# A change to a kernel

A Trainium2 kernel in raw Bass. Each change is traced through the code before it is run; then its result is given, and at the end why.

## The inputs

From the reference program:

~~~python
kernel_name = 'mk_seq_preln_d1_jaxref_r4_ef20d3'
_drawn_inputs = setup_inputs
def setup_inputs(seed: int=0):
    np.random.seed(seed)
    _w = jnp.asarray
    def _L0_attn_setup():
        import jax, jax.numpy as jnp
        import numpy as np
        B, L, DM, ED, N, R, K = (2, 256, 256, 512, 16, 64, 4)
        key = jax.random.key(seed)
        ks = jax.random.split(key, 8)
        s = 0.02
        x = jax.random.normal(ks[0], (B, L, DM), jnp.float32)
        in_proj_w = jax.random.normal(ks[1], (2 * ED, DM), jnp.float32) * s
        conv_w = jax.random.normal(ks[2], (ED, 1, K), jnp.float32) * 0.3
        x_proj_w = jax.random.normal(ks[3], (R + 2 * N, ED), jnp.float32) * s
        dt_proj_w = jax.random.normal(ks[4], (ED, R), jnp.float32) * R ** (-0.5)
        dt_proj_b = jax.random.uniform(ks[5], (ED,), jnp.float32, minval=-4.6, maxval=-2.3)
        A_log = jnp.log(jnp.tile(jnp.arange(1, N + 1, dtype=jnp.float32), (ED, 1)))
        D = jnp.ones((ED,), jnp.float32)
        out_proj_w = jax.random.normal(ks[6], (DM, ED), jnp.float32) * s
        return dict(x=x, in_proj_w=in_proj_w, conv_w=conv_w, x_proj_w=x_proj_w, dt_proj_w=dt_proj_w, dt_proj_b=dt_proj_b, A_log=A_log, D=D, out_proj_w=out_proj_w)
    _L0_attn_in = _L0_attn_setup()
    def _L0_ffn_setup():
        import jax, jax.numpy as jnp
        import numpy as np
        D_MODEL = 256
        EXPERT_DIM = 128
        N_EXPERTS = 8
        TOP_K = 2
        def _sq_relu(h):
            return jnp.square(jax.nn.relu(h))
        key = jax.random.key(seed)
        ks = jax.random.split(key, 6)
        s = 0.02
        x = jax.random.normal(ks[0], (2, 512, D_MODEL), dtype=jnp.float32)
        Ws1 = jax.random.normal(ks[1], (D_MODEL, EXPERT_DIM), dtype=jnp.float32) * s
        Ws2 = jax.random.normal(ks[2], (EXPERT_DIM, D_MODEL), dtype=jnp.float32) * s
        W1 = jax.random.normal(ks[3], (N_EXPERTS, D_MODEL, EXPERT_DIM), dtype=jnp.float32) * s
        W2 = jax.random.normal(ks[4], (N_EXPERTS, EXPERT_DIM, D_MODEL), dtype=jnp.float32) * s
        Wr = jax.random.normal(ks[5], (D_MODEL, N_EXPERTS), dtype=jnp.float32) * s
        return {'x': x, 'Ws1': Ws1, 'Ws2': Ws2, 'W1': W1, 'W2': W2, 'Wr': Wr}
    _L0_ffn_in = _L0_ffn_setup()
    _d = {'L0_attn_x': _L0_attn_in['x'], 'L0_attn_in_proj_w': _L0_attn_in['in_proj_w'], 'L0_attn_conv_w': _L0_attn_in['conv_w'], 'L0_attn_x_proj_w': _L0_attn_in['x_proj_w'], 'L0_attn_dt_proj_w': _L0_attn_in['dt_proj_w'], 'L0_attn_dt_proj_b': _L0_attn_in['dt_proj_b'], 'L0_attn_A_log': _L0_attn_in['A_log'], 'L0_attn_D': _L0_attn_in['D'], 'L0_attn_out_proj_w': _L0_attn_in['out_proj_w'], 'L0_ffn_Ws1': _L0_ffn_in['Ws1'], 'L0_ffn_Ws2': _L0_ffn_in['Ws2'], 'L0_ffn_W1': _L0_ffn_in['W1'], 'L0_ffn_W2': _L0_ffn_in['W2'], 'L0_ffn_Wr': _L0_ffn_in['Wr']}
    _x0 = _d['L0_attn_x']
    _d['L0_attn_x'] = jax.random.normal(jax.random.fold_in(jax.random.key(seed), 1), (8, 1024, 256), dtype=_x0.dtype)
    del _x0
    return _d
def setup_inputs(seed=0):
    import zlib
    import numpy as np
    out = dict(_drawn_inputs(seed))
    spreads = {'L0_attn_D': (1.0, 0.2)}
    factors = {}
    for name, (base, spread) in spreads.items():
        noise = np.random.default_rng([zlib.crc32(name.encode()), seed]).standard_normal(out[name].shape)
        drawn = base * np.exp(spread * noise) if base else spread * noise
        out[name] = jnp.asarray(drawn.astype(out[name].dtype))
    for name, factor in factors.items():
        out[name] = (out[name] * factor).astype(out[name].dtype)
    return out
~~~

## The kernel

This version passes the check below. Parts that the changes do not touch are left out, as marked.

~~~python
from contextlib import ExitStack
import concourse.bass as bass
from concourse import mybir
F32 = mybir.dt.float32
I32 = mybir.dt.int32
ALU = mybir.AluOpType
ACT = mybir.ActivationFunctionType
P = 128
# ... lines 9 to 21 stand in the diff
        for s in range(steps):
            for stage, off, i in places.get(s, ()):
                if 0 <= c + off < n_chunks and (stage, c + off, i) not in at:
                    at[stage, c + off, i] = len(at)
    return at
def mamba_moe(nc, x, in_wT, conv_w, x_wT, dt_wT, dt_b, A_log, D, out_wT, Ws1, Ws2, W1, W2, Wr, out):
    NB, L, DM = x.shape
    ED = out_wT.shape[0]
    N = A_log.shape[1]
    K = conv_w.shape[2]
    R = dt_wT.shape[0]
    F = Ws1.shape[1]
    NE = Wr.shape[1]
    G = ED // P
    KD = DM // P
    TB = CH // P
    HV = L // CH
    NQ = NB * HV
    FX = R + 2 * N
# ... lines 41 to 44 left out
    NP = N // Q
    S = G * NP
    NR = N // RT
    QC = G * NR
    DR, HR, XR, BR, UR = 6, 5, 6, 8, 2
    assert HV == 2 and KD == 2 and FX == 96 and N == 16 and F == P and G == 4 and S == 32
    x_v = x.rearrange("b (h t p) d -> (b h) p t d", h=HV, p=P)
# ... lines 52 to 59 stand in the diff
        def sb(name, shape, dt=F32):
            return ctx.enter_context(nc.sbuf_tensor(name, shape, dt))
        def pb(name, cols=512):
            return ctx.enter_context(nc.psum_tensor(name, [P, cols], F32))
        def sem(name):
            return ctx.enter_context(nc.semaphore(name))
# ... lines 66 to 75 left out
        ident = sb("ident", [P, P])
# ... lines 77 to 82 left out
        xt = sb("xt", [P, TB, DM])
        st = sb("st", [P, TB, 6])
        mv = sb("mv", [P, TB, 2])
        ve = sb("ve", [P, TB])
        rstd = sb("rstd", [P, TB])
        neg = sb("neg", [P, TB])
        shift = sb("shift", [P, TB])
        xnT = [sb(f"xnT{i}", [P, KD, CH]) for i in range(2)]
        xp = sb("xp", [P, G, K - 1 + CH])
        xc = sb("xc", [P, XR, CH])
        gate = [sb(f"gate{i}", [P, TB, ED]) for i in range(2)]
        dbc = sb("dbc", [FX + 1, CH])
# ... lines 95 to 110 left out
        x2n = sb("x2n", [P, TB, DM])
        x2T = sb("x2T", [P, KD, CH])
        h_tok = x2n[:, :, :].rearrange("p t d -> p (t d)")[:, 0:CH].rearrange("p (t f) -> p t f", t=TB)
        hT = x2n[:, :, :].rearrange("p t d -> p (t d)")[:, CH:2 * CH]
# ... lines 115 to 117 left out
        is_top = sb("is_top", [P, NQ, TB, NE])
        den = sb("den", [P, NQ, TB])
        prob = sb("prob", [P, NQ, TB, NE])
        any_p = sb("any_p", [P, 1])
        flag = sb("flag", [1, 1], I32)
# ... lines 123 to 128 stand in the diff
            return PB, b_use[stage, c, i], s_pb, s_pb_out
        s_win, s_wt, s_x, s_xr = sem("s_win"), sem("s_wt"), sem("s_x"), sem("s_xr")
        s_cst, s_cb, s_x2o, s_out = sem("s_cst"), sem("s_cb"), sem("s_x2o"), sem("s_out")
        s_const, s_ident, s_aneg, s_mask, s_wdt = (sem("s_const"), sem("s_ident"), sem("s_aneg"), sem("s_mask"),
                                                   sem("s_wdt"))
        s_da, s_bx, s_scan, s_hl, s_y0, s_hc, s_y, s_gm = (sem("s_da"), sem("s_bx"), sem("s_scan"), sem("s_hl"),
                                                           sem("s_y0"), sem("s_hc"), sem("s_y"), sem("s_gm"))
        s_pa, s_pa_out, s_pb, s_pb_out = sem("s_pa"), sem("s_pa_out"), sem("s_pb"), sem("s_pb_out")
        s_st, s_mv, s_ve, s_rs, s_neg, s_sh, s_xn = (sem("s_st"), sem("s_mv"), sem("s_ve"), sem("s_rs"),
                                                     sem("s_neg"), sem("s_sh"), sem("s_xn"))
        s_halo, s_xp, s_tap, s_xc, s_gate, s_abs, s_ex, s_ln, s_u, s_xcd, s_bd = (
            sem("s_halo"), sem("s_xp"), sem("s_tap"), sem("s_xc"), sem("s_gate"), sem("s_abs"), sem("s_ex"), sem("s_ln"), sem("s_u"),
            sem("s_xcd"), sem("s_bd"))
        s_res, s_st2, s_mv2, s_ve2, s_rs2, s_neg2, s_sh2, s_xn2 = (
            sem("s_res"), sem("s_st2"), sem("s_mv2"), sem("s_ve2"), sem("s_rs2"), sem("s_neg2"), sem("s_sh2"),
            sem("s_xn2"))
        s_max, s_ist, s_gap, s_ge, s_den, s_prob, s_relu, s_h = (
            sem("s_max"), sem("s_ist"), sem("s_gap"), sem("s_ge"), sem("s_den"), sem("s_prob"), sem("s_relu"),
            sem("s_h"))
        s_any, s_flag = sem("s_any"), sem("s_flag")
        r_w, r_x, r_acc, r_h, r_re, r_sq, r_y, r_add, r_out = (
            sem("r_w"), sem("r_x"), sem("r_acc"), sem("r_h"), sem("r_re"), sem("r_sq"), sem("r_y"), sem("r_add"),
            sem("r_out"))
        def pe_bx(e, m):
# ... lines 153 to 155 left out
            if p == 0:
                _, n, _, out = bank_of("ut", c, g)
# ... lines 158 to 160 left out
            for j in range(J):
                for q in range(RT):
                    rows = slice(q * KT, (q + 1) * KT)
                    mm = e.matmul(BX[:, q * CH + j * P:q * CH + (j + 1) * P], uT[rows, g, j, :],
                                  bd[rows, (NR * c + p) % BR, j, :, :].rearrange("p t n -> p (t n)"), start=True,
                                  stop=True, tile_position=(q * KT, 0))
            mm.then_inc(s_bx, 1)
        def pe_skip(e, c, g):
# ... lines 169 to 171 left out
            for t in range(TB):
                mm = e.matmul(Y[m % 2][:, t * P:(t + 1) * P], xc[:, m % XR, t * P:(t + 1) * P], ident[:, :],
                              is_transpose=True, start=(t == 0), stop=False, skip_group_check=True)
            mm.then_inc(s_y0, 1)
        def pe_sum(e, k):
            c, i = divmod(k, S)
            g, p = divmod(i, NP)
            e.wait_ge(s_hc, k + 1)
            for q in range(Q):
                for t in range(TB):
                    mm = e.matmul(Y[(G * c + g) % 2][:, t * P:(t + 1) * P], hs[:, k % HR, q, t * P:(t + 1) * P],
                                  ident[:, :], is_transpose=True, start=False,
# ... lines 184 to 196 stand in the diff
            mm.then_inc(s_pa, 1)
        def pe_z(e, c, t):
            bank, n, done, out = bank_of("z", c, t)
            e.wait_ge(out, n)
            for kk in range(KD):
                mm = e.matmul(bank[:, :], xnT[c % 2][:, kk, t * P:(t + 1) * P], w_in[:, kk, ED:2 * ED], start=(kk == 0),
                              stop=(kk == KD - 1))
            mm.then_inc(done, 1)
        def pe_dbc(e, c, part):
            if part == 0:
                e.wait_ge(s_pa_out, a_use["dbc", c, 0])
            for g in (2 * part, 2 * part + 1):
                e.wait_ge(s_xc, G * c + g + 1)
                mm = e.matmul(PA[0:FX, :], w_x[:, g, :], xc[:, (G * c + g) % XR, :], start=(g == 0), stop=(g == G - 1))
            if part:
                mm.then_inc(s_pa, 1)
        def pe_bt(e, c):
            e.wait_ge(s_pa_out, max(a_use["bt", c, 0], a_use["dbc", c, 0] + 1))
            for j in range(J):
                mm = e.transpose(PA[:, j * FX:(j + 1) * FX], dbc[0:FX, j * P:(j + 1) * P], ident[0:FX, 0:FX])
            mm.then_inc(s_pa, 1)
        def pe_dt(e, c, g):
            bank, n, done, out = bank_of("dt", c, g)
            e.wait_ge(out, n)
            e.wait_ge(s_pa_out, a_use["dbc", c, 0] + 1)
            e.matmul(bank[:, :], w_dt[:, g * P:(g + 1) * P],
                     dbc[:, :].rearrange("f (j q t) -> f q j t", j=J, q=RT), start=True, stop=True).then_inc(done, 1)
        def pe_ut(e, c, g):
            bank, n, done, out = bank_of("ut", c, g)
            e.wait_ge(out, n)
            e.wait_ge(s_u, G * c + g + 1)
            for j in range(J):
                mm = e.transpose(bank[:, j * P:(j + 1) * P], u[:, (G * c + g) % UR, j * P:(j + 1) * P], ident[:, :])
            mm.then_inc(done, 1)
        def pe_yt(e, c, g):
            bank, n, done, out = bank_of("yt", c, g)
            e.wait_ge(out, n)
            e.wait_ge(s_gm, G * c + g + 1)
# ... lines 235 to 249 stand in the diff
            e.wait_ge(s_xn2, c + 1)
            for t in range(TB):
                mm = e.transpose(PB[:, t * P:(t + 1) * P], x2n[:, t, kk * P:(kk + 1) * P], ident[:, :])
            mm.then_inc(s_pb, 1)
        def pe_hidden(e, c, kk):
            e.wait_ge(s_pb_out, max(b_use["hl", c, kk], b_use["otr", c, 1] + 1))
            for t2 in range(2):
                t = 2 * kk + t2
                for k2 in range(KD):
                    mm = e.matmul(PB[:, t2 * (F + NE):(t2 + 1) * (F + NE)], x2T[:, k2, t * P:(t + 1) * P], w_hr[:, k2, :],
                                  start=(k2 == 0), stop=(k2 == KD - 1))
            mm.then_inc(s_pb, 1)
        def pe_htr(e, c):
            e.wait_ge(s_pb_out, b_use["ht", c, 0])
            e.wait_ge(s_relu, 2 * (c + 1))
            for t in range(TB):
                mm = e.transpose(PB[:, t * P:(t + 1) * P], h_tok[:, t, :], ident[:, :])
            mm.then_inc(s_pb, 1)
        def pe_shared(e, c, kk):
            bank, n, done, out = bank_of("o", c, kk)
            e.wait_ge(out, n)
            e.wait_ge(s_pb_out, b_use["ht", c, 0] + 1)
            for t2 in range(2):
                t = 2 * kk + t2
                mm = e.matmul(bank[:, t2 * DM:(t2 + 1) * DM], hT[:, t * P:(t + 1) * P], w_s2[:, :], start=True,
                              stop=True)
            mm.then_inc(done, 1)
        def tensor(e):
            e.wait_ge(s_ident, 1)
            pe_trc(e, 0, 0)
            pe_trc(e, 0, 1)
            e.wait_ge(s_win, 16)
# ... lines 282 to 287 stand in the diff
                        if s == 7:
                            pe_z(e, c + 1, 0)
                        if c == -1 and s == 16:
                            e.wait_ge(s_wt, 16 * 10)
                            e.wait_ge(s_wdt, 2)
                            e.wait_ge(s_const, 7)
                        if s in (16, 18):
                            pe_dbc(e, c + 1, s // 2 - 8)
                        if s == 20:
                            pe_bt(e, c + 1)
                            pe_dt(e, c + 1, 0)
                        if s == 24:
# ... lines 300 to 309 stand in the diff
                        if s == 5:
                            pe_ut(e, c, 1)
                        if s == 6:
# ... lines 313 to 323 stand in the diff
                            pe_yt(e, c, 2)
                    if on(c - 1):
                        if s == 4:
# ... lines 327 to 332 stand in the diff
                            pe_otr(e, c - 1, s - 22)
                        if s in (24, 26):
                            pe_hidden(e, c - 1, s // 2 - 12)
                        if s == 28:
                            pe_htr(e, c - 1)
# ... lines 338 to 345 stand in the diff
                        pe_z(e, c + 1, 1)
                    if s % 2 and 0 <= k + 1 < S * NQ:
                        pe_bx(e, (k + 1) // 2)
            e.wait_ge(s_any, 1)
            e.matmul(PA[0:1, 0:1], any_p[:, :], ones[:, :], start=True, stop=True).then_inc(s_any, 1)
        def act_exp(e, k):
            c, i = divmod(k, S)
            g, p = divmod(i, NP)
            e.wait_ge(s_scan, max(0, Q * (k - DR + 1)))
            if p == 0:
                _, n, _, out = bank_of("dt", c, g)
                e.wait_ge(out, n + 1)
            for q in range(Q):
                n = Q * p + q
                e.activation(da[:, k % DR, q, :], delta[:, g, :], ACT.Exp,
                             scale=a_neg[:, g, n:n + 1]).then_inc(s_da, 1)
# ... lines 362 to 374 stand in the diff
                e.wait_ge(s_pa_out, a_use["xp", c - 1, G - 1] + 1)
            if c % HV == 0:
                e.activation(xp[:, :, 0:K - 1], halo0[:, :, :], ACT.Copy).then_inc(s_halo, 1)
            else:
                e.activation(xp[:, :, 0:K - 1], xp[:, :, CH:CH + K - 1], ACT.Copy).then_inc(s_halo, 1)
        def act_xp(e, c, g):
            e.wait_ge(s_halo, c + 1)
            e.wait_ge(s_pa, a_use["xp", c, g] + 1)
            e.activation(xp[:, g, K - 1:], PA[:, :], ACT.Copy).then_inc(s_xp, 1)
            e.wait_ge(s_xp, G * c + g + 1)
            e.activation(PA[:, :], PA[:, :], ACT.Copy, scale=w_conv[:, g, K - 1:K]).then_inc(s_tap, 1)
        def act_z(e, c, t):
            bank, n, done, out = bank_of("z", c, t)
            e.wait_ge(done, n + 1)
            if t == 0 and c >= 2:
                e.wait_ge(s_pb, b_use["yt", c - 2, G - 1] + 1)
            e.activation(gate[c % 2][:, t, :], bank[:, :], ACT.Copy).then_inc(out, 1)
        def act_silu_x(e, c):
            e.wait_ge(s_pa_out, a_use["xp", c, G - 1] + 1)
# ... lines 394 to 397 left out
        def act_silu_z(e, c):
            e.wait_ge(s_pb_out, b_use["z", c, 1] + 1)
            e.wait_ge(s_pa_out, a_use["z", c, TB - 1] + 1)
            e.activation(gate[c % 2][:, :, :], gate[c % 2][:, :, :], ACT.Silu).then_inc(s_gate, 1)
            e.preload_act_table_set(EXPS)
        def act_dbc(e, c):
            e.wait_ge(s_pa, a_use["dbc", c, 0] + 1)
            if on(c - 1):
                e.wait_ge(s_pa, a_use["bt", c - 1, 0] + 1)
                e.wait_ge(s_pb, b_use["dt", c - 1, G - 1] + 1)
                e.wait_ge(s_cst, 16 * RT * c)
            e.activation(dbc[0:FX, :].rearrange("f (j q t) -> f q j t", j=J, q=RT),
                         PA[0:FX, :].rearrange("f (q j t) -> f q j t", j=J, q=RT), ACT.Copy).then_inc(s_pa_out, 1)
        def act_softplus(e, c, g):
            m = G * c + g
            v = u[:, m % UR, :]
            bank, n, done, _ = bank_of("dt", c, g)
            e.wait_ge(done, n + 1)
            if m >= UR:
                _, n, done, _ = bank_of("ut", *divmod(m - UR, G))
                e.wait_ge(done, n + 1)
            e.activation(v, bank[:, :], ACT.Abs).then_inc(s_abs, 1)
            e.wait_ge(s_abs, m + 1)
            e.activation(v, v, ACT.Exp, scale=-1.0).then_inc(s_ex, 1)
            e.wait_ge(s_ex, m + 1)
            e.activation(v, v, ACT.Ln, bias=1.0).then_inc(s_ln, 1)
        def act_skip(e, c, g):
            m = G * c + g
            e.wait_ge(s_u, m + 1)
            e.wait_ge(s_pa, a_use["dbc", c, 0] + 1)
            v = xc[:, m % XR, :]
            e.activation(v, v, ACT.Copy, scale=d_skip[:, g:g + 1]).then_inc(s_xcd, 1)
        def act_ut(e, c, g):
            bank, n, done, out = bank_of("ut", c, g)
            e.wait_ge(done, n + 1)
            e.wait_ge(s_bx, max(0, QC * (c - 1) + NR * (g + 1)))
            e.activation(uT[:, g, :, :], bank[:, :].rearrange("p (j e) -> p j e", j=J), ACT.Copy).then_inc(out, 1)
        def act_yt(e, c, g):
            bank, n, done, out = bank_of("yt", c, g)
            e.wait_ge(done, n + 1)
            if on(c - 1):
                e.wait_ge(s_pb, b_use["res", c - 1, 1] + 1)
            e.activation(ygT[:, g, :], bank[:, :], ACT.Copy).then_inc(out, 1)
        def act_norm2(e, c):
            e.wait_ge(s_sh2, c + 1)
            e.wait_ge(s_res, 2 * (c + 1))
            if on(c - 1):
                e.wait_ge(s_pa, a_use["o", c - 1, 1] + 1)
            for t in range(TB):
                ins = e.activation(x2n[:, t, :], x1[:, t, :], ACT.Identity, bias=shift2[:, t:t + 1],
                                   scale=rstd2[:, t:t + 1])
            ins.then_inc(s_xn2, 1)
        def act_otr(e, c, kk):
            e.wait_ge(s_pb, b_use["otr", c, kk] + 1)
            if on(c - 1):
                e.wait_ge(s_pb, b_use["hl", c - 1, 1] + 1)
                e.wait_ge(s_x2o, 16 * c)
            e.activation(x2T[:, kk, :], PB[:, :], ACT.Copy).then_inc(s_pb_out, 1)
        def act_gap(e, c):
# ... lines 457 to 459 left out
            e.activation(den[:, c, :], gap_e[:, :], ACT.Identity, bias=1.0).then_inc(s_den, 1)
        def act_hidden(e, c, kk):
            e.wait_ge(s_pb, b_use["hl", c, kk] + 1)
# ... lines 463 to 465 left out
        def act_htr(e, c):
            e.wait_ge(s_pb, b_use["ht", c, 0] + 1)
            e.activation(hT, PB[:, :], ACT.Square).then_inc(s_pb_out, 1)
        def scalar(e):
            e.preload_act_table_set(EXPS)
            e.wait_ge(s_ident, 1)
            act_norm(e, 0)
            act_trc(e, 0, 0)
            act_trc(e, 0, 1)
            e.wait_ge(s_wt, 16 * 10)
            e.activation(a_neg[:, :, :], a_log[:, :, :], ACT.Exp).then_inc(s_aneg, 1)
            e.wait_ge(s_aneg, 1)
            e.activation(a_neg[:, :, :], a_neg[:, :, :], ACT.Copy, scale=-1.0).then_inc(s_aneg, 1)
            e.wait_ge(s_aneg, 2)
            for c in range(-1, NQ + 2):
                for s in range(S):
                    k = S * c + s
# ... lines 483 to 486 left out
                            act_xp(e, c + 1, s // 4)
                        if s == 20:
                            act_softplus(e, c + 1, 0)
                        if s == 30:
                            act_softplus(e, c + 1, 1)
# ... lines 492 to 498 stand in the diff
                    if on(c + 1):
                        if s == 7:
                            act_z(e, c + 1, 0)
                        if s == 14:
                            act_silu_x(e, c + 1)
                        if s == 19:
                            act_dbc(e, c + 1)
                        if s == 24:
# ... lines 507 to 515 stand in the diff
                        if s == 5:
                            act_ut(e, c, 1)
                            act_skip(e, c, 1)
                        if s == 9:
                            act_ut(e, c, 2)
                        if s == 12:
                            act_skip(e, c, 2)
# ... lines 523 to 529 stand in the diff
                            act_yt(e, c, 2)
                    if on(c - 1):
                        if s == 4:
                            act_yt(e, c - 1, 3)
                        if s == 20:
                            act_norm2(e, c - 1)
                        if s in (22, 23):
                            act_otr(e, c - 1, s - 22)
                        if s in (24, 26):
                            act_hidden(e, c - 1, s // 2 - 12)
                        if s == 28:
                            act_htr(e, c - 1)
                        if s == 30:
# ... lines 543 to 552 stand in the diff
            h = c % HV
            e.wait_ge(s_bx, k // 2 + 1)
            e.wait_ge(s_y, max(0, k - HR + 1))
            if h:
                e.wait_ge(s_hl, S * (c // HV) + i + 1)
            for q in range(Q):
                n = Q * p + q
                e.wait_ge(s_da, Q * k + q + 1)
                e.tensor_tensor_scan(hs[:, k % HR, q, :], da[:, k % DR, q, :],
                                     BX[:, :].rearrange("p (t n) -> p n t", n=RT)[:, n % RT, :],
                                     hlast[:, g, n:n + 1] if h else 0.0, ALU.mult, ALU.add).then_inc(s_scan, 1)
# ... lines 564 to 570 stand in the diff
            e.wait_ge(s_neg, c)
            for t in range(TB):
                e.bn_aggr(mv[:, t, :], st[:, t, :]).then_inc(s_mv, 1)
        def dve_tap(e, c, g, kk):
            m = G * c + g
# ... lines 576 to 580 left out
            if kk < K - 2:
                e.scalar_tensor_tensor(out=PA[:, :], in0=xp[:, g, kk:kk + CH], scalar=w_conv[:, g, kk:kk + 1],
                                       in1=PA[:, :], op0=ALU.mult, op1=ALU.add).then_inc(s_tap, 1)
            else:
                e.wait_ge(s_y0, max(0, m - XR + 1))
                e.scalar_tensor_tensor(out=xc[:, m % XR, :], in0=xp[:, g, kk:kk + CH], scalar=w_conv[:, g, kk:kk + 1],
                                       in1=PA[:, :], op0=ALU.mult, op1=ALU.add).then_inc(s_pa_out, 1)
        def dve_stats2(e, c, kk):
            e.wait_ge(s_res, 2 * c + kk + 1)
            for t in (2 * kk, 2 * kk + 1):
                e.bn_stats(st2[:, t, :], x1[:, t, :]).then_inc(s_st2, 1)
# ... lines 592 to 596 left out
        def dve_delta(e, c, g):
            m = G * c + g
            e.wait_ge(s_ln, m + 1)
            if c:
                e.wait_ge(s_da, Q * (S * (c - 1) + NP * (g + 1)))
                e.wait_ge(s_u, m - G + 1)
            bank, _, _, out = bank_of("dt", c, g)
            e.scalar_tensor_tensor(out=delta[:, g, :], in0=bank[:, :], scalar=0.0, in1=u[:, m % UR, :], op0=ALU.max,
                                   op1=ALU.add).then_inc(out, 1)
        def dve_bd(e, c, p):
            if p == 0:
                e.wait_ge(s_pa, a_use["bt", c, 0] + 1)
# ... lines 609 to 612 left out
            b_p = PA[:, 0:J * FX].rearrange("p (j f) -> p j f", j=J)[:, :, lo:lo + RT]
# ... lines 614 to 618 left out
            if p == NR - 1:
                e.wait_ge(s_bd, NR * (c + 1))
                e.nop().then_inc(s_pa_out, 1)
        def dve_gate(e, c, g):
            m = G * c + g
            part = gate[c % 2][:, :, g * P:(g + 1) * P]
            e.wait_ge(s_y, S * c + NP * (g + 1))
            e.wait_ge(s_gate, c + 1)
            e.tensor_tensor(part, part, Y[m % 2][:, :].rearrange("p (t c) -> p t c", t=TB), ALU.mult).then_inc(s_gm, 1)
        def dve_residual(e, c, kk):
            e.wait_ge(s_xr, 16 * (c + 1))
            e.wait_ge(s_pb, b_use["res", c, kk] + 1)
            e.tensor_tensor(x1[:, 2 * kk:2 * kk + 2, :], x1[:, 2 * kk:2 * kk + 2, :],
                            PB[:, :].rearrange("p (t d) -> p t d", t=2), ALU.add).then_inc(s_pb_out, 1)
            e.wait_ge(s_pb_out, b_use["res", c, kk] + 1)
            e.nop().then_inc(s_res, 1)
        def dve_top(e, c, kk):
            e.wait_ge(s_pb, b_use["hl", c, kk] + 1)
# ... lines 637 to 639 left out
            for t2 in range(2):
                e.max(top8[:, 2 * kk + t2, :], lg[:, t2, :]).then_inc(s_max, 1)
            e.wait_ge(s_max, TB * c + 2 * (kk + 1))
            e.tensor_tensor(is_top[:, c, 2 * kk:2 * kk + 2, :], lg,
                            top8[:, 2 * kk:2 * kk + 2, 0:1].broadcast_to([P, 2, NE]), ALU.is_ge).then_inc(s_pb_out, 1)
        def dve_prob(e):
            e.wait_ge(s_den, NQ)
            e.wait_ge(s_pb_out, b_use["hl", NQ - 1, 1] + 1)
            e.scalar_tensor_tensor(out=prob[:, :, :, :].rearrange("p q t n -> p (q t) n"),
                                   in0=den[:, :, :].rearrange("p q (t o) -> p (q t) o", o=1).broadcast_to([P, NQ * TB, NE]),
                                   scalar=1.0, in1=is_top[:, :, :, :].rearrange("p q t n -> p (q t) n"), op0=ALU.is_le,
                                   op1=ALU.mult).then_inc(s_prob, 1)
        def dve_shared(e, c, kk):
            bank, n, done, out = bank_of("o", c, kk)
            e.wait_ge(done, n + 1)
            e.wait_ge(s_xn2, c + 1)
            e.tensor_tensor(x1[:, 2 * kk:2 * kk + 2, :], x1[:, 2 * kk:2 * kk + 2, :],
                            bank[:, :].rearrange("p (t d) -> p t d", t=2), ALU.add).then_inc(out, 1)
        def vector(e):
            e.wait_ge(s_ident, 1)
            e.tensor_reduce(mask[:, :], ident[:, :].rearrange("p (q t) -> p t q", q=RT), mybir.AxisListType.X,
                            ALU.add).then_inc(s_mask, 1)
# ... lines 662 to 667 stand in the diff
            e.wait_ge(s_mask, 1)
            for c in range(-1, NQ + 2):
                for s in range(S):
                    k = S * c + s
                    if on(c):
# ... lines 673 to 686 left out
                    if on(c + 1):
# ... lines 688 to 691 left out
                            dve_bd(e, c + 1, 0)
                            dve_delta(e, c + 1, 0)
                        if s == 23:
                            for p in range(1, NR):
                                dve_bd(e, c + 1, p)
# ... lines 697 to 703 stand in the diff
                            dve_residual(e, c - 1, 1)
                        if s == 17:
                            dve_stats2(e, c - 1, 1)
                        if s == 19:
                            dve_aggr2(e, c - 1)
                        if s == 25:
# ... lines 710 to 722 stand in the diff
                            mybir.AxisListType.X, ALU.max).then_inc(s_any, 1)
            e.wait_ge(s_any, 2)
            e.tensor_scalar(flag[:, :], PA[0:1, 0:1], 1.0, None, ALU.min).then_inc(s_flag, 1)
        def pool_times_c(e, k):
            c, i = divmod(k, S)
            g, p = divmod(i, NP)
            e.wait_ge(s_scan, Q * (k + 1))
            if c % HV == 0:
                e.tensor_copy(hlast[:, g, Q * p:Q * p + Q], hs[:, k % HR, :, CH - 1]).then_inc(s_hl, 1)
                e.wait_ge(s_hl, S * (c // HV) + i + 1)
# ... lines 733 to 736 left out
        def pool_u(e, c, g):
            m = G * c + g
            _, n, _, out = bank_of("dt", c, g)
# ... lines 740 to 744 left out
        def pool_rstd(e, c):
            e.wait_ge(s_mv, TB * (c + 1))
            e.wait_ge(s_xn, c)
            e.tensor_tensor(ve[:, :], mv[:, :, 1], epsv[:, :], ALU.add).then_inc(s_ve, 1)
            e.tensor_tensor(neg[:, :], mv[:, :, 0], minus[:, :], ALU.mult).then_inc(s_neg, 1)
            e.wait_ge(s_ve, c + 1)
            e.tensor_tensor(rstd[:, :], ve[:, :], mhalf[:, :], ALU.pow).then_inc(s_rs, 1)
            e.wait_ge(s_neg, c + 1)
            e.wait_ge(s_rs, c + 1)
            e.tensor_tensor(shift[:, :], neg[:, :], rstd[:, :], ALU.mult).then_inc(s_sh, 1)
# ... lines 755 to 768 left out
        def gpsimd(e):
            e.memset(ident[:, :], 0.0).then_inc(s_const, 1)
# ... lines 771 to 773 left out
            e.memset(epsv[:, :], EPS).then_inc(s_const, 1)
            e.memset(ones[:, :], 1.0).then_inc(s_const, 1)
            e.wait_ge(s_const, 6)
            e.affine_select(out=ident[:, :], in_=ident[:, :], compare_op=ALU.not_equal, fill=1.0, base=0,
                            pattern=[[-1, P]], channel_multiplier=1).then_inc(s_ident, 1)
# ... lines 779 to 784 stand in the diff
                    if on(c):
                        pool_times_c(e, k)
                        if s == 7:
                            pool_u(e, c, 2)
                        if s == 17:
                            pool_u(e, c, 3)
                    if on(c + 1):
                        if s == 21:
                            pool_u(e, c + 1, 0)
                        if s == 31:
                            pool_u(e, c + 1, 1)
                    if s == 19 and on(c - 1):
# ... lines 797 to 808 stand in the diff
                e.wait_ge(s_cb, 16 * 4 * (c - 1))
            for q in range(RT):
                e.dma_start(c_dram[c % HV].rearrange("n (q j t) -> n q j t", j=J, q=RT)[:, q, :, :],
                            dbc[R + N:FX, :].rearrange("n (j q t) -> n q j t", j=J, q=RT)[:, q, :, :]).then_inc(s_cst, 16)
        def sp_cb(e, c, j):
            e.wait_ge(s_cst, 16 * RT * (c + 1))
            if on(c - 1):
                e.wait_ge(s_hc, S * (c - 1) + NP * (G - 1) + 2 * j + 2)
# ... lines 817 to 820 left out
        def sp_xr(e, c):
            if on(c - 1):
                e.wait_ge(s_out, 16 * c)
            e.dma_start(x1[:, :, :], x_v[c]).then_inc(s_xr, 16)
        def sp_x2(e, c):
            e.wait_ge(s_pb_out, b_use["otr", c, 1] + 1)
            e.dma_start(x2_dram[c], x2T[:, :, :]).then_inc(s_x2o, 16)
        def sp_out(e, c):
            e.wait_ge(s_pb_out, b_use["o", c, 0] + 1)
            e.wait_ge(s_pa_out, a_use["o", c, 1] + 1)
# ... lines 831 to 836 stand in the diff
            e.dma_start(w_x[:, :, :], x_wT.rearrange("(g p) f -> p g f", p=P)).then_inc(s_wt, 16)
            e.dma_start(w_dt[0:R, :], dt_wT).then_inc(s_wt, 16)
            e.dma_start(w_dt[FX:FX + 1, :], dt_b.rearrange("(o e) -> o e", o=1)).then_inc(s_wt, 16)
            e.dma_start(d_skip[:, :], D.rearrange("(g p) -> p g", p=P),
                        allow_slow_non_contiguous=True).then_inc(s_wt, 16)
            e.dma_start(w_out[:, :, :], out_wT.rearrange("(g p) d -> p g d", p=P)).then_inc(s_wt, 16)
            e.dma_start(w_hr[:, :, 0:F], Ws1.rearrange("(k p) f -> p k f", p=P)).then_inc(s_wt, 16)
            e.dma_start(w_s2[:, :], Ws2).then_inc(s_wt, 16)
            e.dma_start(w_hr[:, :, F:F + NE], Wr.rearrange("(k p) e -> p k e", p=P)).then_inc(s_wt, 16)
            for c in range(-1, NQ + 2):
# ... lines 847 to 854 stand in the diff
                        sp_xr(e, c - 1)
                    if s == 24 and on(c - 1):
                        sp_x2(e, c - 1)
                    if on(c + 1):
                        if s == 20:
# ... lines 860 to 865 left out
        def routed_sync(e):
            e.wait_ge(s_out, 16 * NQ)
            e.wait_ge(s_x2o, 16 * NQ)
            e.wait_ge(s_hc, S * NQ)
            e.dma_start(wr1, W1.rearrange("e (k p) f -> p e k f", p=P)).then_inc(r_w, 16)
            e.dma_start(wr2, W2.rearrange("e f d -> f e d")).then_inc(r_w, 16)
            for c in range(NQ):
                e.wait_ge(r_h, NE * c)
                e.dma_start(xnT[0][:, :, :], x2_dram[c]).then_inc(r_x, 16)
# ... lines 875 to 878 left out
            e.wait_ge(r_out, 16 * NQ)
        def routed_tensor(e):
            e.wait_ge(r_w, 32)
            for c in range(NQ):
                e.wait_ge(r_x, 16 * (c + 1))
                for i in range(NE):
                    m = NE * c + i
                    e.wait_ge(r_re, m)
                    for kk in range(KD):
                        mm = e.matmul(PA[:, :], wr1[:, i, kk, :], xnT[0][:, kk, :], start=(kk == 0), stop=(kk == KD - 1))
                    mm.then_inc(r_h, 1)
                    e.wait_ge(r_sq, m + 1)
                    e.wait_ge(r_add, TB * m)
                    for t in range(TB):
                        mm = e.matmul(Y[t // 2][:, (t % 2) * DM:(t % 2 + 1) * DM], hT[:, t * P:(t + 1) * P], wr2[:, i, :],
                                      start=True, stop=True)
                    mm.then_inc(r_y, 1)
        def routed_scalar(e):
            for m in range(NQ * NE):
                e.wait_ge(r_h, m + 1)
                e.wait_ge(r_y, m)
                e.activation(hT[:, :], PA[:, :], ACT.Relu).then_inc(r_re, 1)
                e.wait_ge(r_re, m + 1)
                e.activation(hT[:, :], hT[:, :], ACT.Square).then_inc(r_sq, 1)
        def routed_vector(e):
            for c in range(NQ):
# ... lines 905 to 916 left out
        def _(e):
# ... lines 918 to 922 left out
            e.wait_ge(s_out, 16 * NQ)
            e.wait_ge(s_x2o, 16 * NQ)
# ... lines 925 to 970 left out
~~~

## The check

Each version is built for the chip and then run in the instruction-level simulator with its race detector on. The run must end, and the outputs must be finite and agree with the reference within bounds. A version can fail by a data race, a semaphore race, a deadlock, NaN or inf, wrong values, a read of memory that it has not written, or a refusal by the build. The simulator fills memory that was never written with NaN and refuses most reads of bytes that still belong to an earlier tile.

## Change 1, to the kernel above

~~~diff
--- before.py
+++ after.py
@@ -9,13 +9,13 @@
 CH = 512
 EPS = 1e-5
 EXPS = "natural_log_exp_and_others"
-BANK_A = {0: [("xp", 1, 0)], 3: [("o", -2, 1)], 4: [("xp", 1, 1)], 7: [("z", 1, 0)], 8: [("xp", 1, 2)],
-          12: [("xp", 1, 3)], 16: [("dbc", 1, 0)], 20: [("bt", 1, 0)], 24: [("z", 1, 2)], 26: [("ut", 1, 0)],
-          27: [("yt", 0, 0)], 28: [("z", 1, 3)], 29: [("yt", 0, 1)], 30: [("trc", 2, 0)], 31: [("trc", 2, 1)]}
-BANK_B = {2: [("o", -2, 0)], 4: [("yt", -1, 3)], 5: [("ut", 0, 1)], 6: [("dt", 0, 2)], 9: [("ut", 0, 2)],
-          10: [("res", -1, 0)], 14: [("res", -1, 1)], 17: [("dt", 0, 3)], 19: [("ut", 0, 3)], 20: [("dt", 1, 0)],
-          22: [("otr", -1, 0)], 23: [("otr", -1, 1), ("z", 1, 1)], 24: [("hl", -1, 0)], 26: [("hl", -1, 1)],
-          28: [("ht", -1, 0)], 29: [("yt", 0, 2)], 30: [("dt", 1, 1)]}
+BANK_A = {0: [("xp", 1, 0)], 2: [("trc", 2, 1)], 3: [("o", -2, 1)], 4: [("xp", 1, 1)], 7: [("z", 1, 0)],
+          8: [("xp", 1, 2)], 12: [("xp", 1, 3)], 16: [("dbc", 1, 0)], 20: [("bt", 1, 0)], 24: [("z", 1, 2)],
+          26: [("ut", 1, 0)], 28: [("yt", 0, 0)], 29: [("yt", 0, 1)], 30: [("z", 1, 3)]}
+BANK_B = {1: [("trc", 2, 0)], 2: [("o", -2, 0)], 4: [("yt", -1, 3)], 5: [("ut", 0, 1)], 6: [("dt", 0, 2)],
+          9: [("ut", 0, 2)], 10: [("res", -1, 0)], 14: [("res", -1, 1)], 16: [("dt", 0, 3)], 19: [("ut", 0, 3)],
+          20: [("dt", 1, 0)], 22: [("otr", -1, 0)], 23: [("otr", -1, 1), ("z", 1, 1)], 24: [("hl", -1, 0)],
+          26: [("hl", -1, 1)], 28: [("ht", -1, 0)], 29: [("yt", 0, 2)], 30: [("dt", 1, 1)]}
 def bank_uses(places, n_chunks, steps, before):
     at = {u: i for i, u in enumerate(before)}
     for c in range(-1, n_chunks + 2):
@@ -52,8 +52,8 @@
     out_v = out.rearrange("b (h t p) d -> (b h) p t d", h=HV, p=P)
     c_dram = nc.dram_tensor("c_scratch", (HV, N, CH), F32, kind="Internal").ap()
     x2_dram = nc.dram_tensor("x2_scratch", (NQ, P, KD, CH), F32, kind="Internal").ap()
-    a_use = bank_uses(BANK_A, NQ, S, [("trc", 0, 0), ("trc", 0, 1)])
-    b_use = bank_uses(BANK_B, NQ, S, [])
+    a_use = bank_uses(BANK_A, NQ, S, [("trc", 0, 1)])
+    b_use = bank_uses(BANK_B, NQ, S, [("trc", 0, 0)])
     def on(c):
         return 0 <= c < NQ
     with ExitStack() as ctx:
@@ -123,6 +123,8 @@
         BX = pb("BX", RT * CH)
         Y = [pb("Y0"), pb("Y1")]
         PA, PB = pb("PA"), pb("PB")
+        def x_in(c):
+            return x2n if c == 1 else xt
         def bank_of(stage, c, i):
             if (stage, c, i) in a_use:
                 return PA, a_use[stage, c, i], s_pa, s_pa_out
@@ -184,13 +186,16 @@
                                   stop=(p == NP - 1 and q == Q - 1), skip_group_check=True)
             mm.then_inc(s_y, 1)
         def pe_trc(e, c, kk):
+            bank, n, done, out = bank_of("trc", c, kk)
             e.wait_ge(s_xn, c + 1)
-            e.wait_ge(s_pa_out, a_use["trc", c, kk])
+            e.wait_ge(out, n)
             for t in range(TB):
-                mm = e.transpose(PA[:, t * P:(t + 1) * P], xt[:, t, kk * P:(kk + 1) * P], ident[:, :])
-            mm.then_inc(s_pa, 1)
+                mm = e.transpose(bank[:, t * P:(t + 1) * P], x_in(c)[:, t, kk * P:(kk + 1) * P], ident[:, :])
+            mm.then_inc(done, 1)
         def pe_xp(e, c, g):
             e.wait_ge(s_pa_out, max(a_use["xp", c, g], a_use["trc", c, 1] + 1))
+            if g == 0:
+                e.wait_ge(s_pb_out, b_use["trc", c, 0] + 1)
             for kk in range(KD):
                 mm = e.matmul(PA[:, :], w_in[:, kk, g * P:(g + 1) * P], xnT[c % 2][:, kk, :], start=(kk == 0),
                               stop=(kk == KD - 1))
@@ -235,15 +240,15 @@
             for t in range(TB):
                 mm = e.transpose(bank[:, t * P:(t + 1) * P], gate[c % 2][:, t, g * P:(g + 1) * P], ident[:, :])
             mm.then_inc(done, 1)
-        def pe_out(e, c, t):
+        def pe_out(e, c, t, part=0):
             kk, t2 = divmod(t, 2)
             if t2 == 0:
                 e.wait_ge(s_pb_out, max(b_use["res", c, kk], b_use["yt", c, G - 1] + 1))
                 e.wait_ge(s_pa_out, a_use["yt", c, 1] + 1)
-            for g in range(G):
+            for g in range(part * G // 2, G if part or t != 1 else G // 2):
                 mm = e.matmul(PB[:, t2 * DM:(t2 + 1) * DM], ygT[:, g, t * P:(t + 1) * P], w_out[:, g, :],
                               start=(g == 0), stop=(g == G - 1))
-            if t2:
+            if t == 3 or part:
                 mm.then_inc(s_pb, 1)
         def pe_otr(e, c, kk):
             e.wait_ge(s_pb_out, b_use["otr", c, kk])
@@ -282,6 +287,8 @@
             for c in range(-1, NQ + 2):
                 for s in range(S):
                     k = S * c + s
+                    if s == 16 and on(c):
+                        pe_dt(e, c, 3)
                     if on(c + 1):
                         if s in (0, 4, 8, 12):
                             pe_xp(e, c + 1, s // 4)
@@ -300,10 +307,9 @@
                             pe_z(e, c + 1, 2)
                         if s == 26:
                             pe_ut(e, c + 1, 0)
-                        if s == 28:
-                            pe_z(e, c + 1, 3)
                         if s == 30:
                             pe_dt(e, c + 1, 1)
+                            pe_z(e, c + 1, 3)
                     if on(c):
                         if s % NP == 2:
                             pe_skip(e, c, s // NP)
@@ -313,11 +319,9 @@
                             pe_dt(e, c, 2)
                         if s == 9:
                             pe_ut(e, c, 2)
-                        if s == 17:
-                            pe_dt(e, c, 3)
                         if s == 19:
                             pe_ut(e, c, 3)
-                        if s == 27:
+                        if s == 28:
                             pe_yt(e, c, 0)
                         if s == 29:
                             pe_yt(e, c, 1)
@@ -327,6 +331,8 @@
                             pe_yt(e, c - 1, 3)
                         if s in (10, 11):
                             pe_out(e, c - 1, s - 10)
+                        if s == 12:
+                            pe_out(e, c - 1, 1, 1)
                         if s in (14, 15):
                             pe_out(e, c - 1, s - 12)
                         if s in (22, 23):
@@ -338,8 +344,8 @@
                     if on(c - 2):
                         if s in (2, 3):
                             pe_shared(e, c - 2, s - 2)
-                    if s in (30, 31) and on(c + 2):
-                        pe_trc(e, c + 2, s - 30)
+                    if s in (1, 2) and on(c + 2):
+                        pe_trc(e, c + 2, s - 1)
                     if 0 <= k - 2 < S * NQ:
                         pe_sum(e, k - 2)
                     if s == 23 and on(c + 1):
@@ -362,13 +368,14 @@
         def act_norm(e, c):
             e.wait_ge(s_sh, c + 1)
             for t in range(TB):
-                ins = e.activation(xt[:, t, :], xt[:, t, :], ACT.Identity, bias=shift[:, t:t + 1], scale=rstd[:, t:t + 1])
+                ins = e.activation(x_in(c)[:, t, :], x_in(c)[:, t, :], ACT.Identity, bias=shift[:, t:t + 1], scale=rstd[:, t:t + 1])
             ins.then_inc(s_xn, 1)
         def act_trc(e, c, kk):
-            e.wait_ge(s_pa, a_use["trc", c, kk] + 1)
+            bank, n, done, out = bank_of("trc", c, kk)
+            e.wait_ge(done, n + 1)
             if on(c - 2):
                 e.wait_ge(s_pa, a_use["z", c - 2, TB - 1] + 1)
-            e.activation(xnT[c % 2][:, kk, :], PA[:, :], ACT.Copy).then_inc(s_pa_out, 1)
+            e.activation(xnT[c % 2][:, kk, :], bank[:, :], ACT.Copy).then_inc(out, 1)
         def act_halo(e, c):
             if on(c - 1):
                 e.wait_ge(s_xp, G * c)
@@ -492,7 +499,7 @@
                     if on(c):
                         if s == 6:
                             act_softplus(e, c, 2)
-                        if s == 17:
+                        if s == 16:
                             act_softplus(e, c, 3)
                     if 0 <= k + DR - 1 < S * NQ:
                         act_exp(e, k + DR - 1)
@@ -507,9 +514,6 @@
                             act_z(e, c + 1, 2)
                         if s == 26:
                             act_ut(e, c + 1, 0)
-                        if s == 28:
-                            act_z(e, c + 1, 3)
-                            act_silu_z(e, c + 1)
                     if on(c):
                         if s == 0:
                             act_skip(e, c, 0)
@@ -523,7 +527,7 @@
                         if s == 19:
                             act_ut(e, c, 3)
                             act_skip(e, c, 3)
-                        if s == 27:
+                        if s == 28:
                             act_yt(e, c, 0)
                         if s == 29:
                             act_yt(e, c, 1)
@@ -543,10 +547,16 @@
                             act_gap(e, c - 1)
                     if s == 23 and on(c + 1):
                         act_z(e, c + 1, 1)
-                    if s == 27 and on(c + 2):
-                        act_norm(e, c + 2)
-                    if s in (30, 31) and on(c + 2):
-                        act_trc(e, c + 2, s - 30)
+                    if s == 27 and on(c + 3):
+                        act_norm(e, c + 3)
+                    if s == 30 and on(c + 1):
+                        act_z(e, c + 1, 3)
+                    if s == 0 and c == -1:
+                        act_norm(e, 1)
+                    if s in (1, 2) and on(c + 2):
+                        act_trc(e, c + 2, s - 1)
+                    if s == 2 and on(c):
+                        act_silu_z(e, c)
         def dve_scan(e, k):
             c, i = divmod(k, S)
             g, p = divmod(i, NP)
@@ -564,7 +574,7 @@
         def dve_stats(e, c, half):
             e.wait_ge(s_x, 16 * (c + 1))
             for t in (2 * half, 2 * half + 1):
-                e.bn_stats(st[:, t, :], xt[:, t, :]).then_inc(s_st, 1)
+                e.bn_stats(st[:, t, :], x_in(c)[:, t, :]).then_inc(s_st, 1)
         def dve_aggr(e, c):
             e.wait_ge(s_st, TB * (c + 1))
             e.wait_ge(s_sh, c)
@@ -662,6 +672,9 @@
             dve_stats(e, 0, 0)
             dve_stats(e, 0, 1)
             dve_aggr(e, 0)
+            dve_stats(e, 1, 0)
+            dve_stats(e, 1, 1)
+            dve_aggr(e, 1)
             e.wait_ge(s_wt, 16 * 10)
             e.memset(w_dt[R:FX, :], 0.0).then_inc(s_wdt, 1)
             e.memset(dbc[FX:FX + 1, :], 1.0).then_inc(s_wdt, 1)
@@ -697,7 +710,7 @@
                         if s == 31:
                             dve_delta(e, c + 1, 1)
                     if on(c - 1):
-                        if s == 11:
+                        if s == 13:
                             dve_residual(e, c - 1, 0)
                         if s == 15:
                             dve_stats2(e, c - 1, 0)
@@ -710,13 +723,13 @@
                             dve_top(e, c - 1, 0)
                         if s == 27:
                             dve_top(e, c - 1, 1)
-                    if on(c + 2):
+                    if on(c + 3):
                         if s == 7:
-                            dve_stats(e, c + 2, 0)
-                        if s == 19:
-                            dve_stats(e, c + 2, 1)
+                            dve_stats(e, c + 3, 0)
+                        if s == 11:
+                            dve_stats(e, c + 3, 1)
                         if s == 25:
-                            dve_aggr(e, c + 2)
+                            dve_aggr(e, c + 3)
             dve_prob(e)
             e.wait_ge(s_prob, 1)
             e.tensor_reduce(any_p[:, :], prob[:, :, :, :].rearrange("p q t n -> p (q t n)"),
@@ -779,6 +792,7 @@
             e.wait_ge(s_ident, 1)
             e.nop().then_inc(s_const, 1)
             pool_rstd(e, 0)
+            pool_rstd(e, 1)
             for c in range(-1, NQ + 2):
                 for s in range(S):
                     k = S * c + s
@@ -797,12 +811,13 @@
                         pool_rstd2(e, c - 1)
                     if s == 28 and on(c - 1):
                         pool_gap(e, c - 1)
-                    if s == 25 and on(c + 2):
-                        pool_rstd(e, c + 2)
+                    if s == 25 and on(c + 3):
+                        pool_rstd(e, c + 3)
         def sp_x(e, c):
-            if on(c - 1):
-                e.wait_ge(s_pa, a_use["trc", c - 1, 1] + 1)
-            e.dma_start(xt[:, :, :], x_v[c]).then_inc(s_x, 16)
+            if c >= 2:
+                e.wait_ge(s_pb, b_use["trc", c - 1 if c > 2 else 0, 0] + 1)
+                e.wait_ge(s_pa, a_use["trc", c - 1 if c > 2 else 0, 1] + 1)
+            e.dma_start(x_in(c)[:, :, :], x_v[c]).then_inc(s_x, 16)
         def sp_c(e, c):
             e.wait_ge(s_pa_out, a_use["dbc", c, 0] + 1)
             if c >= 2:
@@ -831,6 +846,7 @@
             e.dma_start(out_v[c], x1[:, :, :]).then_inc(s_out, 16)
         def sync(e):
             sp_x(e, 0)
+            sp_x(e, 1)
             e.dma_start(w_in[:, :, :], in_wT.rearrange("(k p) e -> p k e", p=P)).then_inc(s_win, 16)
             e.dma_start(w_conv[:, :, :], conv_w.rearrange("(g p) o k -> p g (o k)", p=P)).then_inc(s_wt, 16)
             e.dma_start(a_log[:, :, :], A_log.rearrange("(g p) n -> p g n", p=P)).then_inc(s_wt, 16)
@@ -847,8 +863,8 @@
                 for s in range(S):
                     if s == 1 and on(c):
                         sp_cb(e, c, 3)
-                    if s == 1 and on(c + 2):
-                        sp_x(e, c + 2)
+                    if s == 3 and on(c + 3):
+                        sp_x(e, c + 3)
                     if s == 4 and on(c - 2):
                         sp_out(e, c - 2)
                     if s == 5 and on(c - 1):
~~~

### Trace

1. The diff, hunk by hunk.
 - Tables: `("trc",2,0)` moves to BANK_B slot 1, `("trc",2,1)` to BANK_A slot 2; yt0 goes 27→28, z3 28→30, dt3 17→16.
 - Initial lists: A starts with trc(0,1), B with trc(0,0).
 - `x_in(c)`: chunk 1 uses `x2n`, the others `xt`.
 - `pe_trc`, `act_trc`: bank from `bank_of`. `pe_xp` g=0 gains a PB wait.
 - `pe_out`: token 1 split into g 0..1 and g 2..3 (at s=12).
 - PE, ACT, DVE, Pool and SP schedules: norm work moves to chunk c+3; chunk 1 is handled in the prologue; `act_silu_z` moves to s=2 of on(c).
 - `sp_x`: new waits, issued at s==3 for c+3.

2. Table order against PE issue order, bank A. With NQ = 8·2 = 16, iteration c gives: 0 xp0, 2 trc(c+2,1), 3 o(c-2,1), 4 xp1, 7 z0, 8 xp2, 12 xp3, 16 dbc, 20 bt, 24 z2, 26 ut0, 28 yt0, 29 yt1, 30 z3. PE issues xp at 0/4/8/12, pe_trc(kk=1) at 2, pe_shared(kk=1) at 3, yt at 28/29 and z3 at 30. These agree. Bank B: 1 trc, 2 o(kk=0), 4 yt3, 5 ut1, 6 dt2, 9 ut2, 10 and 14 res, 16 dt3, 19 ut3, 20 dt0, 22 otr0, 23 otr1 then z1, 24, 26, 28, 29 yt2, 30 dt1. PE order is the same, with z1 still after otr1 at s=23.

3. The first iteration, c=-1. A: trc(0,1)=0, xp(0,0)=1, trc(1,1)=2, xp(0,1)=3, z(0,0)=4, xp2=5, xp3=6, dbc=7, bt=8, z2=9, ut0=10, z3=11 (yt0 is off). B: trc(0,0)=0, trc(1,0)=1, dt(0,0)=2, z(0,1)=3, dt(0,1)=4. `pe_xp(0,0)` waits s_pa_out ≥ max(1,1) and s_pb_out ≥ 1; both halves of xnT[0] are written. For kk=1 of chunk 0, `bank_of` tests a_use first, and no trc tuple is in both tables, so the bank is unambiguous.

4. Does the second-use xp wait cover trc? For c=1, xp(1,0) at iteration 0 waits on trc(1,1)=2 in A and trc(1,0)=1 in B, both issued one iteration earlier. Covered. For g>0, `pe_xp` follows g=0 on PE.

5. ACT in iteration -1: s=0 runs `act_norm(1)`, s=1 `act_trc(1,0)`, s=2 `act_trc(1,1)`. `act_norm(1)` waits s_sh ≥ 2. That needs Pool `pool_rstd(1)` in its prologue: s_mv ≥ 8, s_xn ≥ 1. DVE prologue `dve_stats(1)` waits s_x ≥ 32, and `dve_aggr(1)` waits s_st ≥ 8, s_sh ≥ 1 and s_neg ≥ 1. ACT's `act_norm(0)` gives s_xn=1 before anything dependent. No cycle. DVE next waits s_wt, an SP load.
 Does st overwrite race? `dve_stats(1)` writes st after `dve_aggr(0)` read it on DVE, with only s_x ≥ 32 as a wait.

6. That WAR on `st`: is it a race? Both are DVE instructions in order. In the old code stats(c+1) also followed aggr(c) on the same queue, with s_x waits for data loaded after trc. SP's `sp_x(1)` previously waited PE's trc(0,1), which follows s_xn, s_sh, s_rs, s_mv: that chain put aggr(0) complete before. Now `sp_x(1)` has no wait at c=1, so stats(1) may be issued directly behind aggr(0) with no semaphore ordering. The Trainium skill (VectorE) states that the next op does not start until the pipeline empties, a start-to-start gap and not a visibility fence; its measured stale case is a read-after-write. Here aggr(0) at t=3 reads `st[:,3,:]`, while stats(1) writes `st[:,0,:]` first, after aggr has read its inputs in stream order. A same-engine in-order write after a read is ordered by the in-order datapath: the reader consumed its input before the following op writes. Passing-code parallels exist: `dve_top(kk=1)` writes other slices, so they do not decide it. A printed case is `act_norm2` writing x2n, with waits for PE readers only. `dve_tap` reads PA in place under unseen waits. ACT: `act_xp` reads PA then writes PA in place, waiting s_xp, which waits the first reader; that wait may exist for this very WAR or for xp.

7. Other same-engine WARs in the passing code. `dve_gate` g+2 and the scan's `hs` ring: `dve_scan` rewrites hs after s_y. `pool_rstd`: `ve` is rewritten after `s_xn, c`, which orders prior reads. `dve_aggr` waits `s_sh, c` and `s_neg, c` for cross-engine readers. `act_silu_x` is followed by act_skip on the same xc with s_u. For `top8`: `dve_top(c+1)` writes top8 after is_top(c)'s read on DVE, ordered anyway by s_pb chains. In-engine: `act_softplus` writes v with Abs, then waits s_abs for Exp, a RAW. For `h_tok`, unseen. `act_halo` at c%HV≠0 reads xp and act_xp waits s_halo before overwriting it; `e.wait_ge(s_halo, c + 1)` serves WAR on columns CH.. for that case too, and RAW order of the halo. `pool_rstd(1)` overwrites `neg` after chunk 0's reads with an s_xn ≥ 1 wait. So the author waits for most same-engine WARs, but the skill gives strict FIFO for DVE and records no stale WAR.

8. `mv` and `st` once more: `dve_aggr(0)` waits s_st ≥ 4 for its RAW. Is the WAR transitively reached by s_x ≥ 32? No: the DMA of x(1) depends on nothing. In later trips stats(c+3,0) at s=7 follows aggr(c+2) at s=25 of the previous iteration; s_x depends on `sp_x(c+3)`, which waits only on trc(c+2,·) for c+3>2. trc(c+2) needs s_xn ≥ c+3, hence aggr complete. For `sp_x(2)`, issued at iteration -1 s=3, the wait is on trc(0,·), which does not cover aggr(1). stats(2,0) at iteration -1 s=7 then follows aggr(1) on DVE with scan work absent, but DVE taps of chunk 0 at s=1 and s=5 wait on PE and ACT, which passed s_xn(1) at ACT s=0. ACT's `act_xp(0,0)` may issue before `act_norm(1)` at s=0, but xp at s=4 follows it. So only aggr(0)→stats(1) is bare.

9. Is `xt` free for chunk 2? `sp_x(2)` waits trc(0,0) and trc(0,1), the last readers of xt for chunk 0; stats(0) precede through s_xn. For chunk 3 at iteration 0 s=3: waits trc(2,·), issued by PE at iteration 0 s=1,2. General: `sp_x(c+3)` after trc(c+2). Good. SP at s=3 comes before sp_out(c-2) at s=4 and sp_xr at s=5; PE trc(c+2,1) at s=2 needs no SP item from later in the same iteration: s_pa_out reaches trc via xp(c+1,0)'s taps. No cycle.

10. `x2n` for chunk 1: written by DMA without a wait at start, read by stats, norm, trc(1). Its next writer is `act_norm2(0)` at iteration 1 s=20. It waits s_sh2 ≥ 1, s_res; PE trc(1,1) finished in iteration -1, and `act_trc(1,1)` on ACT waited s_pa for it, `act_trc(1,0)` for PB. Ordered. DVE reads of x2n precede s_sh.

11. `act_norm(2)` at iteration -1 s=27: s_sh ≥ 3; `shift`/`rstd` rewritten by pool_rstd(2) at s=25 after s_xn ≥ 2. stats(2) at 7 and 11, aggr at 25: fine. Trc(2) at iteration 0 s=1,2 needs s_xn ≥ 3. `act_norm(c+3)` changes xt after SP data; good. xnT[c%2] for chunk c+2 is written at iteration c s=1,2: readers are xp(c) and z(c) of iteration c-1, last z(c,3) at s=30. `act_trc(2)` waits s_pa for z(0,3), index 11+1. PE order places z(c,3) after z(c,1) in PB at s=23. All readers earlier. Good.

12. `act_silu_z(c)` at iteration c s=2: waits s_pb_out for z(c,1), s_pa_out for z(c,3), done by ACT earlier. First consumer `dve_gate(c,0)` needs s_gate after sums p=7, s≈9. Fine. It runs on c=0..15, all chunks. `preload_act_table_set` restores EXPS; Silu's preload is not printed in the moved part, but the call body is unchanged.

13. ACT order at s=30: `act_softplus(c+1,1)` precedes `act_z(c+1,3)`; PE issues dt1 then z3. yt1 in A is read at ACT s=29. `act_trc(c+2,0)` at s=1 follows dt(c,1) in PB, freed by dve_delta at s=31: DVE waits s_ln, given by ACT at s=30. Fine. trc at A slot 2 waits on xp(c+1,0), released by DVE taps, whose inputs are ACT's s=0. In PB, o(c-2,0) waits trc's release by ACT s=1. Good.

14. `pe_out` split: t=0 at s=10: range(0,4), no inc. t=1 part 0: range(0, 2), start at g=0. t=1 part 1: range(2,4), stop at g=3, inc. t=2: full, t=3: full, inc by `t == 3`. PE between s=11 and 12 does not write PB (no B use at 11 or 12). t=0's data survives as before. One inc per half, so res(0) counts agree. `dve_residual` moves to 13, before res(1) at 14. `pe_dt(c,3)` at 16 waits for res(1), released at DVE s=15 region; the DVE slot for that residual is printed unchanged.

15. dt3 at 16: u[3%2] reuse waits ut1; `act_softplus(c,3)` at 16 precedes act_exp for k+5, group 3 starts k=24, needed from s=19. The `pe_dt(c,3)` is placed before pe_dbc(c+1), which overwrites dbc at ACT s=19. ACT waits b_use dt(c,3)+1. Fine. DVE's delta for 3 is in omitted lines and unchanged, still at or after its place.

16. Weighing: banks, counts and slots close. The riskiest new access is stats(1) writing `st` directly behind aggr(0)'s reads; strict DVE FIFO with its drain closes it as far as the Trainium skill goes. A strict race detector could object to that pair; otherwise x2n's reuse is closed by `act_trc`'s waits. The forecast leans to a pass.

Verdict before the run: it passes the check (chance of passing: 72 in 100).

### Result

The version failed with a semaphore race.

~~~text
SemaphoreRace: DVE (I-2828) waits for semaphore $102 s_x >= 16, which can be met by SP (I-52) (incremented it to 16) and also by SP (I-53) (incremented it to 32): on hardware the wait may pass after either.
~~~

## Trying a fix

The message says that the DVE wait `s_x >= 16`, which is `dve_stats(0)`'s, can be met by either of two SP increments. Change 1 put `sp_x(e, 1)` directly behind `sp_x(e, 0)`, and its `c >= 2` guard leaves chunk 1 without a wait. Both loads can therefore be in flight, and chunk 1's increments can help to reach 16 while `xt` is still incomplete. The same slip follows one chunk later: `sp_x(2)` waits only for the transposes of chunk 0, so its increment is not ordered after the 32 that `dve_stats(1)` counts. A repair must order each increment after those before it. Waiting for `16 * c` at the head of `sp_x` covers both places and keeps the early loads and the `x2n` buffer.

~~~diff
--- before.py
+++ after.py
@@ -815,4 +815,5 @@
                         pool_rstd(e, c + 3)
         def sp_x(e, c):
+            e.wait_ge(s_x, 16 * c)
             if c >= 2:
                 e.wait_ge(s_pb, b_use["trc", c - 1 if c > 2 else 0, 0] + 1)
~~~

Each load of `s_x` now starts only after all earlier loads have reached their full count, so 16 and 32 each have one meaning. The new wait needs only DMAs already issued by SP, hence no cycle; at c=0 it asks for zero. From chunk 3 on it repeats what the transposes imply. The remaining risk is a second fault behind this one, such as `st` rewritten by `dve_stats(1)` straight after `dve_aggr(0)`. Chance of passing: 80 in 100.

The patched version failed with a data race.

~~~text
RaceCondition: Single-core race (core 0)
WRITE(st) without proper synchronization with prior op READ(st) which is DVE instruction #6, but this WRITE is only synchronized with DVE instructions through #5.
Prior Instruction I-2852 : DVE BNStatsAggregate wait:S[s_neg]>=0 out=[dt.float32@mv_set:[[8, 128], [1, 2]]] in=[dt.float32@st_set:[[24, 128], [1, 6]]]  update:S[s_mv]++1
Current Instruction I-2857 : DVE BNStats wait:S[s_x]>=32 out=[dt.float32@st_set:[[24, 128], [1, 6]]] in=[dt.float32@x2n_set:[[1024, 128], [1, 256]]]  update:S[s_st]++1
~~~

### A second try, on top of the first

The first fault is gone: the `s_x` message does not return, and a data race that it had hidden now shows. The DVE read of `st` numbered 6 is the first `bn_aggr` of `dve_aggr(0)`; the `tensor_reduce` and four `bn_stats` precede it. The rewriting `bn_stats` of `dve_stats(1)` waits only for `s_x >= 32`. DVE has waited for `s_st >= 4`, which vouches for instructions through 5 and not for the aggregates. Steps 6 and 8 of the trace saw this bare pair, but step 6 dismissed it as ordered by the queue. Change 1 caused it by adding `dve_stats(e, 1, 0)` behind `dve_aggr(e, 0)` with an early load. `s_mv` counts four completed aggregates per chunk, so a wait for `TB * c` in `dve_stats` supplies the order, also for `aggr(1)` before `stats(2)`.

~~~diff
--- before.py
+++ after.py
@@ -573,4 +573,5 @@
                                      hlast[:, g, n:n + 1] if h else 0.0, ALU.mult, ALU.add).then_inc(s_scan, 1)
         def dve_stats(e, c, half):
+            e.wait_ge(s_mv, TB * c)
             e.wait_ge(s_x, 16 * (c + 1))
             for t in (2 * half, 2 * half + 1):
~~~

All four aggregates of the preceding chunk must complete before any `bn_stats` rewrites `st`. They stand earlier in DVE's own order and need nothing from the new statistics, so no cycle arises; later `s_mv` increments follow the wait. The other prologue buffers `mv`, `ve`, `neg`, `rstd` and `shift` are already ordered through `s_sh` or `s_xn`. Some risk stays in moved slots that rest on left-out lines, such as those of `u` or `gate`. Chance of passing: 82 in 100.

The patched version passed the check.

With the two failed runs before it, this run shows that the check asks for both orders and that together they suffice; the patched version was not run on a chip. Both reported faults are cured. No run shows that a chip would meet the fault on `st`, where the reader stands before the rewriter in one DVE queue; the second wait supplies the order that the check demands. The first try's sentence "A repair must order each increment after those before it" is stricter than the rule: an increment ordered after the wait itself is safe too. It gives up the overlap of the first two `x` loads: SP holds the second, and the weight loads behind it, until the first has landed. No run tested the wait for chunk 2 alone. From chunk 3 on both added waits repeat existing order.

## Why change 1 failed

The Trainium skill's DMA page gives the first rule: with two DMAs in flight on one semaphore, the later one's engine completions can fill the count before the earlier has landed. Before the change, the second load waited for trc(0,1), hence until DVE's wait `s_x >= 16` had passed. A chip is exposed to stale bytes of `xt`; that is not run.

The second rule is the race detector's: a compute instruction that only writes a buffer, as `bn_stats` writes `st`, must be ordered after an earlier reader's completion, on one engine too. The old chain through trc(0,1) gave that order as well.

The trace in hindsight. Step 5 stopped short. It accepted "`dve_stats(1)` waits s_x ≥ 32" and never asked what else could meet chunk 0's wait. Step 6 even wrote "Now `sp_x(1)` has no wait at c=1", and step 8 "the DMA of x(1) depends on nothing", but both used this only for the reuse of `st`. Step 9 looked only at data reuse for `sp_x(2)` and missed that its waits on chunk 0's transposes leave x(1)'s load unordered.

Steps 6 and 8 did find the bare pair on `st`, and step 16 named a detector's objection as the risk. The second run bore that objection out. For this check, the false sentence is step 6's "A same-engine in-order write after a read is ordered by the in-order datapath". Step 6 also left open what the `s_xp` wait inside `act_xp` is for: the second activation does not touch `xp`, so that wait orders the rewrite of `PA` after the same engine's read of it, the very kind of order that `st` lacked. Step 16 had set the objection aside for the DVE's FIFO and drain, although step 6 had noted that the skill calls the drain no visibility fence. For this check, a pair found with no semaphore between reader and rewriter should have counted as a likely failure.

To carry over. When a change lets a second DMA start before the consumer of the first has passed its wait, check whether both increment one semaphore, and whether the removed wait also ordered the reuse of a buffer on the consumer's own engine.
